# A change to a kernel

A Trainium2 kernel in raw Bass. Each change is traced through the code before it is run; then its result is given, and at the end why.

## The inputs

From the reference program:

~~~python
kernel_name = 'mk_adj_resnorm_d2_adj_r2_90fb25'
~~~

The reference program's inputs, by name, type and shape:

~~~text
x: float32 [64, 128, 128]
adj: float32 [128, 128]
L0_gnn_Wg0: float32 [128, 128]
L0_gnn_bg0: float32 [128]
L0_gnn_Wg1: float32 [128, 128]
L0_gnn_bg1: float32 [128]
L0_gnn_Wih: float32 [4, 512, 128]
L0_gnn_Whh: float32 [4, 512, 128]
L0_gnn_bih: float32 [4, 512]
L0_gnn_bhh: float32 [4, 512]
L1_gnn_W: float32 [128, 384]
~~~

## The kernel

This version passes the check below. Parts that the changes do not touch are left out, as marked.

~~~python
from contextlib import ExitStack
import concourse.bass as bass
from concourse import mybir
ALU = mybir.AluOpType
ACT = mybir.ActivationFunctionType
AX_X = mybir.AxisListType.X
F32 = mybir.dt.float32
F32R = mybir.dt.float32r
BF16 = mybir.dt.bfloat16
BATCH, STEPS, DIM = 64, 128, 128
P = 128
GB = 4
GROUPS = BATCH // GB
HEADS = 4
HEAD_DIM = DIM // HEADS
MAX_SKIP = 4
EPS = 1e-5
MASKED = -1e30
QUARTERS = (0, 1, 2, 3)
# ... lines 20 to 44 stand in the diff
    after = (p + 1, 0) if last else (p, pair + 1)
    order = [(p, pair, step, side) for step in range(1, p - 1) for side in range(2)]
    order.append((p, pair, p - 1, 0))
    if not final:
        order.append((*after, 0, 0))
    order.append((p, pair, p - 1, 1))
    if not final:
        order.append((*after, 0, 1))
# ... lines 53 to 67 stand in the diff
def reach(engine, semaphore, count):
    if not isinstance(count, int) or count > 0:
        engine.wait_ge(semaphore, count)
def build(nc, x, adj, Wg0, bg0, Wg1, bg1, Wih, Whh, bih, bhh, Wqkv, out):
    x_groups = x.rearrange("(g b) t d -> g t b d", b=GB)
    out_groups = out.rearrange("(g b) t d -> g t b d", b=GB)
    with ExitStack() as ctx:
        def sem(name):
            return ctx.enter_context(nc.semaphore(name))
        def sb(stack, name, shape, dtype=F32):
            return stack.enter_context(nc.sbuf_tensor(name, shape, dtype))
        bank = ctx.enter_context(nc.psum_tensor("bank", [P, 8, 512], F32))
        ident = sb(ctx, "ident", [P, P])
        ident_bf = sb(ctx, "ident_bf", [P, P], BF16)
        mask = sb(ctx, "mask", [P, 1, P], BF16)
        wqkv = sb(ctx, "wqkv", [P, 3 * DIM])
# ... lines 84 to 97 stand in the diff
        wg0 = sb(gcn_mem, "wg0", [P, DIM])
        wg1 = sb(gcn_mem, "wg1", [P, DIM])
        bg0_rows = sb(gcn_mem, "bg0_rows", [P, DIM])
        bg1_rows = sb(gcn_mem, "bg1_rows", [P, DIM])
        bias0 = sb(gcn_mem, "bias0", [P, 1, DIM])
        bias1 = sb(gcn_mem, "bias1", [P, 1, P])
        raw = state[:].rearrange("k t b -> k (t b)")[:, 0:2 * MAX_SKIP * 4 * P].rearrange(
            "k (w p q r) -> k w p q r", w=2, p=MAX_SKIP, q=4)
        wih_raw, whh_raw = raw[:, 0], raw[:, 1]
        b_raw = sb(gcn_mem, "b_raw", [4 * MAX_SKIP, 2, P])
        b_sum = sb(gcn_mem, "b_sum", [4 * MAX_SKIP, P])
        ax = [sb(gcn_mem, f"ax{q}", [P, GB * STEPS]) for q in range(2)]
        pre0 = [sb(gcn_mem, f"pre0{q}", [P, GB, DIM]) for q in range(2)]
        h0 = [sb(gcn_mem, f"h0{q}", [P, GB, DIM]) for q in range(2)]
# ... lines 112 to 121 stand in the diff
        gate = [[sb(step_mem, f"gate{q}{k}", [P, N]) for k in QUARTERS] for q in range(2)]
        in_cell = [sb(step_mem, f"in_cell{q}", [P, N]) for q in range(2)]
# ... lines 124 to 127 left out
        hid_lo = [sb(step_mem, f"hid_lo{q}", [P, N], F32R) for q in range(2)]
        step_mem.close()
# ... lines 130 to 143 stand in the diff
        z = [sb(attn_mem, f"z{q}", [P, GB, DIM]) for q in range(2)]
        res = [sb(attn_mem, f"res{q}", [P, GB, DIM]) for q in range(2)]
# ... lines 146 to 161 stand in the diff
        x_in = [sem(f"x_in{q}") for q in range(2)]
        zeroed, ident_made, ident_bf_made = sem("zeroed"), sem("ident_made"), sem("ident_bf_made")
# ... lines 164 to 166 left out
        ah_mm, ah_copied, hw_mm, pre1_done, hi1_done, lo1_done = (
            sem(s) for s in ("ah_mm", "ah_copied", "hw_mm", "pre1_done", "hi1_done", "lo1_done"))
        wT_mm, w_hi_done, w_lo_done = sem("wT_mm"), sem("w_hi_done"), sem("w_lo_done")
        bias_sum, bias_mm, bias_done = sem("bias_sum"), sem("bias_mm"), sem("bias_done")
        gate1_mm, gate1_done, cell1_done, tanh1_done, hid1_done, hid1_hi_done, pass1_done = (
            sem(s) for s in ("gate1_mm", "gate1_done", "cell1_done", "tanh1_done", "hid1_done", "hid1_hi_done", "pass1_done"))
        gate_mm, gate_done = sem("gate_mm"), sem("gate_done")
        in_cell_done, kept_done = sem("in_cell_done"), sem("kept_done")
        cell_done, tanh_done, hid_done, hid_hi_done, job_done = (
            sem(s) for s in ("cell_done", "tanh_done", "hid_done", "hid_hi_done", "job_done"))
        hg_done, hgT_mm, y_done, bn1_done, mv1_done, rstd1_done, x1_done, x1_kept = (
            sem(s) for s in ("hg_done", "hgT_mm", "y_done", "bn1_done", "mv1_done", "rstd1_done", "x1_done", "x1_kept"))
# ... lines 179 to 184 left out
        stored = [sem(f"stored{q}") for q in range(2)]
        s_mm, max_done, exp_done, pT_mm, pT_done, pv_mm = (
# ... lines 187 to 202 stand in the diff
            with engine.Fori(0, (GROUPS - 4) // 2) as i:
                for side in range(2):
                    body(i * 2 + (4 + side), side)
            for g in range(GROUPS, GROUPS + 4):
                body(g, g % 2)
        def weight_quads(g):
# ... lines 209 to 215 stand in the diff
                start = 1 if p == 2 else 0
                if start:
                    for j in body_jobs(p, 0):
                        job(j)
                if LAST_PAIR[p] - start > 1:
                    with engine.Fori(start, LAST_PAIR[p]) as pair:
                        for j in body_jobs(p, pair):
                            job(j)
# ... lines 224 to 233 stand in the diff
                    body(i * 2 + (4 + side), side)
            for g in range(GROUPS - 2, GROUPS + 2):
                body(g, g % 2)
        def exists(g):
            return not isinstance(g, int) or 0 <= g < GROUPS
        block = ctx.enter_context(nc.Block())
        @block.sync
        def _(sp):
            sp.dma_start(adj_nat[:], adj).then_inc(adj_in, 16)
# ... lines 243 to 253 stand in the diff
                    load_x(i * 2 + (2 + q), q)
            def piece_loads(g, q):
                if exists(g + 2):
                    if isinstance(g, int) and g < 0:
                        sp.wait_ge(ax_mm, GROUPS)
                    reach(sp, y_done, g + 1)
                    sp.dma_start(xr[q][:], x_groups[g + 2]).then_inc(x_in[q], 16)
            def piece_keys(g, q):
                if exists(g + 1):
                    r = (q + 1) % 2
                    if isinstance(g, int) and g < 1:
                        sp.wait_ge(k_zeroed, r + 1)
                    sp.wait_ge(kT_done, g + 2)
                    reach(sp, s_mm, (g - 1) * GB + GB)
                    for h in range(HEADS):
                        rows = slice(h * HEAD_DIM, (h + 1) * HEAD_DIM)
                        sp.dma_start(k_diag[r][rows, :, h, :], kT[r][rows, :, :]).then_inc(k_in[r], 16)
            def piece_store(g, q):
                if exists(g - 2):
                    sp.wait_ge(res_done, g - 1)
                    sp.dma_start(out_groups[g - 2], res[q][:]).then_inc(stored[q], 16)
            def body(g, q):
# ... lines 276 to 282 stand in the diff
        def _(pool):
            pool.memset(ident[:], 0.0).then_inc(zeroed, 1)
            pool.wait_ge(zeroed, 1)
            pool.affine_select(out=ident[:], in_=ident[:], compare_op=ALU.not_equal, fill=1.0, base=0,
# ... lines 287 to 296 stand in the diff
                reach(pool, hgT_mm, g - 1)
                pool.tensor_copy(hg[q][:], state[:, :, bass.ds(g * GB, GB)].rearrange("k t b -> k b t")).then_inc(hg_done, 1)
            def rstd(g, q, mv, mv_done, var, var_done, rstd, rstd_done):
                if not exists(g):
                    return
                pool.wait_ge(mv_done, g + 1)
                pool.tensor_tensor(var[q][:], mv[q][:, :, 1], eps[:], ALU.add).then_inc(var_done, 1)
                pool.wait_ge(var_done, g + 1)
                pool.tensor_tensor(rstd[q][:], var[q][:], minus_half[:], ALU.pow).then_inc(rstd_done, 1)
            def keep_x1(g, q):
                if not exists(g):
                    return
                pool.wait_ge(x1_done, (g + 1) * GB)
# ... lines 310 to 319 stand in the diff
            pe.wait_ge(adj_in, 16)
            pe.transpose(bank[:, 0, 0:P], adj_nat[:], ident[:]).then_inc(prep_pe, 1)
            pe.wait_ge(prep_act, 1)
            pe.wait_ge(gcn_weights_in, 64)
# ... lines 324 to 333 stand in the diff
                pe.wait_ge(x_in[q], g * 8 + (16 - 8 * q))
                reach(pe, ax_copied, g)
                for b in range(GB):
                    mm = pe.matmul(bank[:, AX_BANK, b * P:(b + 1) * P], xr[q][:, b, :], adjT[:], start=True, stop=True)
                mm.then_inc(ax_mm, 1)
            def adj_h(g, q):
# ... lines 340 to 343 left out
                for b in range(GB):
                    mm = pe.matmul(bank[:, AH_BANK, b * P:(b + 1) * P], h0[q][:, b, :], adjT[:], start=True, stop=True)
                mm.then_inc(ah_mm, 1)
            def times_wg0(g, q):
# ... lines 348 to 351 left out
                for b in range(GB):
                    mm = pe.matmul(bank[:, XW_BANK, b * P:(b + 1) * P], ax[q][:, b * P:(b + 1) * P], wg0[:], start=True, stop=True)
                mm.then_inc(xw_mm, 1)
            def times_wg1(g, q):
# ... lines 356 to 358 left out
                reach(pe, pre1_done, g)
                pe.matmul(bank[:, HW_BANK, :], wg1[:], ah[q][:], start=True, stop=True).then_inc(hw_mm, 1)
            def pass1_gates(g, q):
# ... lines 362 to 373 stand in the diff
                    raw, p = quads[n][0], quads[n][3]
# ... lines 375 to 386 stand in the diff
                adj_x(g, q)
                turn_weights(g)
                pass1_gates(g - 3, r)
                adj_h(g - 1, r)
# ... lines 391 to 417 stand in the diff
                pe.wait_ge(hg_done, g + 1)
                reach(pe, x1T_done, g)
                for b in range(GB):
                    mm = pe.transpose(bank[:, HG_BANK, b * P:(b + 1) * P], hg[q][:, b, :], ident[:])
                mm.then_inc(hgT_mm, 1)
            def piece_x1T(g, q):
                if not exists(g):
                    return
                pe.wait_ge(x1_done, (g + 1) * GB)
                for b in range(GB):
                    mm = pe.transpose(bank[:, HG_BANK, b * P:(b + 1) * P], x1[q][:, b, :], ident[:])
                mm.then_inc(x1T_mm, 1)
            def piece_qk(g, q):
                if not exists(g):
                    return
                if isinstance(g, int) and g == 0:
                    pe.wait_ge(qkv_weights_in, 16)
                pe.wait_ge(x1T_done, g + 1)
                reach(pe, scaled_done, g - 2)
                pe.matmul(bank[:, K_BANK, :], wqkv[:, DIM:2 * DIM], x1T[q][:], start=True, stop=True).then_inc(k_mm, 1)
                reach(pe, v_done, g)
                pe.matmul(bank[:, Q_BANK, :], wqkv[:, 0:DIM], x1T[q][:], start=True, stop=True).then_inc(q_mm, 1)
            def piece_v(g, q):
                if not exists(g):
                    return
                pe.wait_ge(qT_done, g + 1)
                for b in range(GB):
                    mm = pe.matmul(bank[:, Q_BANK, b * P:(b + 1) * P], x1T[q][:, b * P:(b + 1) * P],
                                   wqkv[:, 2 * DIM:3 * DIM], start=True, stop=True)
                mm.then_inc(v_mm, 1)
            def piece_o(g, q):
# ... lines 449 to 452 left out
                for b in range(GB):
                    mm = pe.transpose(bank[:, K_BANK, b * P:(b + 1) * P], oT[q][:, b * P:(b + 1) * P], ident[:])
                mm.then_inc(o_mm, 1)
            def scores(g, q, b):
                if not exists(g):
                    return
                n = g * GB + b
                if b == 0:
# ... lines 461 to 466 stand in the diff
                pe.matmul(out_bank, qT[q][:, b * P:(b + 1) * P], k_diag[q][:, b, :, :], start=True, stop=False)
                pe.matmul(out_bank, ident_bf[:], mask[:].to_broadcast([P, HEADS, P]), start=False, stop=True).then_inc(s_mm, 1)
            def turn_probs(g, b):
# ... lines 470 to 474 left out
                for h in range(HEADS):
                    mm = pe.transpose(bank[:, PT_BANK[b % 2], h * P:(h + 1) * P], probs[b % 2][:, h, :], ident[:])
                mm.then_inc(pT_mm, 1)
            def values(g, q, b):
# ... lines 479 to 482 left out
                if b == 0:
                    pe.wait_ge(v_done, g + 1)
                    reach(pe, oT_done, g)
                for h in range(HEADS):
                    rows = slice(h * HEAD_DIM, (h + 1) * HEAD_DIM)
# ... lines 488 to 493 stand in the diff
                piece_x1T(g + 1, r)
                turn_probs(g - 1, 2)
# ... lines 496 to 503 left out
                piece_v(g + 1, r)
                values(g - 1, r, 3)
                scores(g, q, 3)
# ... lines 507 to 519 stand in the diff
            act.wait_ge(ident_made, 1)
            act.copy(ident_bf[:], ident[:]).then_inc(ident_bf_made, 1)
            def copy_ax(g, q):
# ... lines 523 to 526 left out
                act.copy(ax[q][:], bank[:, AX_BANK, :]).then_inc(ax_copied, 1)
# ... lines 528 to 533 left out
            def copy_ah(g, q):
# ... lines 535 to 538 left out
                act.copy(ah[q][:], bank[:, AH_BANK, :]).then_inc(ah_copied, 1)
            def relu1(g, q):
                if not exists(g):
                    return
                act.wait_ge(pre1_done, g + 1)
                reach(act, gate1_mm, (g - 1) * 3)
                act.activation(h1_hi[q][:], pre1[q][:], ACT.Relu).then_inc(hi1_done, 1)
            def pass1_gates(g, q):
                if not exists(g):
                    return
                for n, k in enumerate(gates_of(0)):
                    act.wait_ge(gate1_mm, g * 3 + (n + 1))
                    act.activation(gate1[q][n][:], bank[:, GATE1_BANK[n], :], GATE_FUNCTION[k],
                                   bias=gate_bias[:, k:k + 1]).then_inc(gate1_done, 1)
            def pass1_tanh(g, q):
# ... lines 554 to 556 left out
                act.activation(cell1_tanh[q][:], cell1[q][:], ACT.Tanh).then_inc(tanh1_done, 1)
            def split_weights(g):
                for n in weight_quads(g):
# ... lines 560 to 569 stand in the diff
                copy_ax(g, q)
                split_weights(g)
# ... lines 572 to 576 left out
            def job(j):
                p = j.p
                if not (isinstance(j.number, int) and j.number < 2):
# ... lines 580 to 590 stand in the diff
                act.wait_ge(x1T_mm, g + 1)
                reach(act, v_mm, g - 1)
                act.copy(x1T[q][:], bank[:, HG_BANK, :]).then_inc(x1T_done, 1)
            def copy_qT(g, q):
                if not exists(g):
                    return
                act.wait_ge(q_mm, g + 1)
                reach(act, s_mm, (g - 1) * GB)
                act.mul(qT[q][:], bank[:, Q_BANK, :], HEAD_DIM ** -0.5).then_inc(qT_done, 1)
            def copy_kT(g, q):
                if not exists(g):
                    return
                act.wait_ge(k_mm, g + 1)
                reach(act, k_in[q], g * 32 - 32 * q)
                act.copy(kT[q][:], bank[:, K_BANK, :].rearrange("k (b t) -> k b t", b=GB)).then_inc(kT_done, 1)
# ... lines 606 to 617 left out
            def copy_pT(g, b):
                if not exists(g):
                    return
                n = g * GB + b
# ... lines 622 to 627 stand in the diff
                exponentials(g, q, 0)
                copy_pT(g - 1, 2)
                exponentials(g, q, 1)
                copy_kT(g + 1, r)
                copy_qT(g + 1, r)
                copy_pT(g - 1, 3)
                exponentials(g, q, 2)
# ... lines 635 to 641 stand in the diff
            dve.tensor_scalar(mask[:, 0, :], adj_nat[:], 0.0, MASKED, ALU.is_equal, ALU.mult).then_inc(mask_made, 1)
            dve.wait_ge(prep_pe, 3)
# ... lines 644 to 646 left out
            dve.wait_ge(lstm_weights_in, 16 * 4)
            dve.tensor_tensor(b_sum[:], b_raw[:, 0, :], b_raw[:, 1, :], ALU.add).then_inc(bias_sum, 1)
            def add0(g, q):
# ... lines 650 to 653 left out
                dve.tensor_tensor(pre0[q][:], bank[:, XW_BANK, :].rearrange("t (b d) -> t b d", b=GB),
                                  bias0[:].to_broadcast([P, GB, DIM]), ALU.add).then_inc(pre0_done, 1)
            def add1(g, q):
# ... lines 657 to 660 left out
                dve.tensor_tensor(pre1[q][:].rearrange("k (b t) -> k b t", b=GB),
                                  bank[:, HW_BANK, :].rearrange("k (b t) -> k b t", b=GB),
                                  bias1[:].to_broadcast([P, GB, STEPS]), ALU.add).then_inc(pre1_done, 1)
# ... lines 664 to 669 left out
            def pass1_cell(g, q):
# ... lines 671 to 673 left out
                dve.tensor_tensor(cell1[q][:], gate1[q][0][:], gate1[q][1][:], ALU.mult).then_inc(cell1_done, 1)
            def group_states(buffer, g):
                return buffer[:, :, bass.ds(g * GB, GB)].rearrange("k t b -> k b t")
            def pass1_hidden(g, q):
# ... lines 678 to 680 left out
                dve.wait_ge(gate1_done, g * 3 + 3)
                dve.tensor_tensor(group_states(state, g), gate1[q][2][:].rearrange("k (b t) -> k b t", b=GB),
                                  cell1_tanh[q][:].rearrange("k (b t) -> k b t", b=GB), ALU.mult).then_inc(hid1_done, 1)
# ... lines 684 to 688 left out
            def pass1_lo(g, q):
# ... lines 690 to 692 left out
                dve.tensor_tensor(group_states(state_lo, g), group_states(state, g), group_states(state_hi, g).bitcast(F32),
                                  ALU.subtract).then_inc(pass1_done, 1)
            def split_weights(g):
# ... lines 696 to 702 stand in the diff
                add1(g - 2, q)
                pass1_hi(g - 4, q)
# ... lines 705 to 711 left out
            def job(j):
# ... lines 713 to 715 left out
                dve.wait_ge(gate_done, j.gates + 2)
                if j.step == 0:
                    dve.tensor_tensor(c, i_, g_, ALU.mult).then_inc(cell_done, 1)
                else:
                    new = columns(in_cell[j.turn], p)
                    dve.tensor_tensor(new, i_, g_, ALU.mult).then_inc(in_cell_done, 1)
                    dve.wait_ge(gate_done, j.gates + 3)
                    dve.tensor_tensor(c, f_, c, ALU.mult).then_inc(kept_done, 1)
                    dve.wait_ge(in_cell_done, j.later + 1)
                    dve.wait_ge(kept_done, j.later + 1)
                    dve.tensor_tensor(c, c, new, ALU.add).then_inc(cell_done, 1)
                if j.step == p - 1:
                    full, hi, lo = (window(s, j) for s in (state, state_hi, state_lo))
                else:
# ... lines 730 to 740 stand in the diff
                n = g * GB + b
                dve.wait_ge(s_mm, n + 1)
                reach(dve, exp_done, n - 1)
                dve.tensor_reduce(neg_max[b % 2][:], bank[:, S_BANK[b % 2], :].rearrange("i (h j) -> i h j", h=HEADS),
                                  AX_X, ALU.max, negate=True).then_inc(max_done, 1)
            def partial_stats(source, stats, bn_done):
                for b in range(GB):
                    last = dve.bn_stats(stats[:, b, :], source[:, b, :])
                last.then_inc(bn_done, 1)
            def mean_var(g, stats, mv, mv_done):
                if not exists(g):
                    return
                for b in range(GB):
                    last = dve.bn_aggr(mv[:, b, :], stats[:, b, :])
                last.then_inc(mv_done, 1)
# ... lines 756 to 758 left out
            def residual1(g, q):
                if not exists(g):
                    return
                dve.wait_ge(hgT_mm, g + 1)
                dve.wait_ge(x_in[q], g * 8 + (16 - 8 * q) + 16 * (GROUPS // 2))
                reach(dve, x1_done, (g - 1) * GB)
                dve.tensor_tensor(y[q][:], bank[:, HG_BANK, :].rearrange("t (b d) -> t b d", b=GB), xr[q][:],
                                  ALU.add).then_inc(y_done, 1)
                dve.wait_ge(y_done, g + 1)
                partial_stats(y[q], stats1[q], bn1_done)
            def norm1(g, q):
                if not exists(g):
                    return
                dve.wait_ge(rstd1_done, g + 1)
                reach(dve, x1_kept, g - 1)
                reach(dve, x1T_mm, g - 1)
                for b in range(GB):
                    dve.tensor_scalar(x1[q][:, b, :], y[q][:, b, :], mv1[q][:, b, 0:1], rstd1[q][:, b:b + 1],
                                      ALU.subtract, ALU.mult).then_inc(x1_done, 1)
            def copy_v(g, q):
                if not exists(g):
                    return
                dve.wait_ge(v_mm, g + 1)
                reach(dve, pv_mm, (g - 1) * GB)
                dve.tensor_copy(v[q][:], bank[:, Q_BANK, :].rearrange("t (b d) -> t b d", b=GB)).then_inc(v_done, 1)
# ... lines 784 to 793 left out
            def residual2(g, q):
# ... lines 795 to 803 left out
                dve.tensor_tensor(z[q][:], z[q][:], x1_all[:, bass.ds(g * GB, GB), :], ALU.add).then_inc(z_done, 1)
                dve.wait_ge(z_done, g + 1)
                partial_stats(z[q], stats2[q], bn2_done)
            def norm2(g, q):
# ... lines 808 to 810 left out
                reach(dve, stored[q], g * 8 - 8 * q)
                for b in range(GB):
# ... lines 813 to 818 stand in the diff
                reciprocal(g - 1, r)
                residual2(g - 2, q)
# ... lines 821 to 826 left out
                mean_var(g + 2, stats1[q], mv1[q], mv1_done)
                norm2(g - 2, q)
                copy_oT(g - 1, r)
# ... lines 830 to 836 stand in the diff
    import numpy as np
# ... lines 838 to 841 left out
    for name in _INPUTS:
        a = np.ascontiguousarray(inputs[name])
        arrays[f"in_{name}"] = a
        args.append(nc.dram_tensor(f"in_{name}", a.shape, mybir.dt.from_np(a.dtype), kind="ExternalInput").ap())
    args.append(nc.dram_tensor("out_dram", (BATCH, STEPS, DIM), F32, kind="ExternalOutput").ap())
# ... lines 847 to 849 left out
~~~

## The check

Each version is built for the chip and then run in the instruction-level simulator with its race detector on. The run must end, and the outputs must be finite and agree with the reference within bounds. A version can fail by a data race, a semaphore race, a deadlock, NaN or inf, wrong values, a read of memory that it has not written, or a refusal by the build. The simulator fills memory that was never written with NaN and refuses most reads of bytes that still belong to an earlier tile.

## Change 1, to the kernel above

~~~diff
--- before.py
+++ after.py
@@ -20,25 +20,28 @@
 GATE_I, GATE_F, GATE_G, GATE_O = QUARTERS
 GATE_FUNCTION = {GATE_I: ACT.Sigmoid, GATE_F: ACT.Sigmoid, GATE_G: ACT.Tanh, GATE_O: ACT.Sigmoid}
 WINDOWS = {p: STEPS // p for p in range(2, MAX_SKIP + 1)}
-CHUNK = {2: 8, 3: 7, 4: 8}
-PAIRS = {p: WINDOWS[p] // CHUNK[p] // 2 for p in CHUNK}
-assert all(PAIRS[p] * 2 * CHUNK[p] == WINDOWS[p] for p in CHUNK)
+CHUNK = {2: 8, 3: 8, 4: 16}
+PAIRS = {p: BATCH // CHUNK[p] // 2 for p in CHUNK}
+assert all(WINDOWS[p] * CHUNK[p] <= 512 and PAIRS[p] * 2 * CHUNK[p] == BATCH for p in CHUNK)
 def gates_of(step):
     return (GATE_I, GATE_G, GATE_O) if step == 0 else (GATE_I, GATE_G, GATE_F, GATE_O)
 class Job:
-    def __init__(self, p, pair, step, side, number, gates, later, turn, gates_of_last, distance):
+    def __init__(self, p, pair, step, side, number, gates, later, turn, gates_of_last, distance, unsplit, unsplit_then, final):
         self.p, self.pair, self.step, self.side = p, pair, step, side
         self.number, self.gates, self.later, self.turn = number, gates, later, turn
         self.gates_of_last = gates_of_last
-        self.before = number - distance + 1
+        self.final = final
+        self.split = number - unsplit
+        self.before = number - (distance - 1 + unsplit_then)
 LAST_PAIR = {p: PAIRS[p] - 1 for p in PAIRS}
 START = {2: (2, 6, 0)}
 for _p in range(3, MAX_SKIP + 1):
     START[_p] = tuple(n + PAIRS[_p - 1] * m for n, m in
                       zip(START[_p - 1], (2 * (_p - 1), 8 * (_p - 2) + 6, 2 * (_p - 2))))
-ALL_JOBS = 2 + sum(2 * p * PAIRS[p] for p in PAIRS) - 2
+ALL_JOBS = sum(2 * p * PAIRS[p] for p in PAIRS)
+ALL_GATES = sum((8 * (p - 1) + 6) * PAIRS[p] for p in PAIRS)
 def first_jobs():
-    return [Job(2, 0, 0, side, side, 3 * side, 0, side, 3, 1) for side in range(2)]
+    return [Job(2, 0, 0, side, side, 3 * side, 0, side, 3, 1, 0, 0, False) for side in range(2)]
 def body_jobs(p, pair):
     last = isinstance(pair, int) and pair == LAST_PAIR[p]
     final = last and p == MAX_SKIP
@@ -53,15 +56,20 @@
     place = {(0, 0): -3, (0, 1): -1}
     if p == 2 and isinstance(pair, int) and pair == 0:
         place = {(0, 0): -2, (0, 1): -1}
+    unsplit = 2 if final else 0
+    unsplit_at = {(0, 0): 1 if final else 0, (0, 1): unsplit}
     jobs0, gates0, later0 = START[p]
     gates, later, gates_of_last, jobs = 0, 0, 3, []
     for n, (p_, pair_, step, side) in enumerate(order):
         distance = n - place[step - 1, side] if step > 0 else 1
         jobs.append(Job(p_, pair_, step, side, pair * (2 * p) + (jobs0 + n), pair * (8 * (p - 1) + 6) + (gates0 + gates),
-                        pair * (2 * (p - 1)) + (later0 + later), n % 2, gates_of_last, distance))
+                        pair * (2 * (p - 1)) + (later0 + later), n % 2, gates_of_last, distance,
+                        unsplit, unsplit_at.get((step - 1, side), 0), final))
         if step > 0:
-            place[step, side] = n
+            place[step, side], unsplit_at[step, side] = n, unsplit
             later += 1
+        if p_ == MAX_SKIP and step == p_ - 1:
+            unsplit += 1
         gates_of_last = len(gates_of(step))
         gates += gates_of_last
     return jobs
@@ -84,14 +92,33 @@
         xr = [sb(ctx, f"xr{q}", [P, GB, DIM]) for q in range(2)]
         state = sb(ctx, "state", [P, STEPS, BATCH])
         k_diag = [sb(ctx, f"k_diag{q}", [P, GB, HEADS, STEPS]) for q in range(2)]
+        gate_bias = sb(ctx, "gate_bias", [P, 4 * MAX_SKIP])
+        pass1_mem = ExitStack()
+        h1_lo = [sb(pass1_mem, f"h1_lo{q}", [P, GB * STEPS], F32R) for q in range(2)]
+        gate1 = [[sb(pass1_mem, f"gate1{q}{k}", [P, GB * STEPS]) for k in range(3)] for q in range(2)]
+        cell1 = [sb(pass1_mem, f"cell1{q}", [P, GB * STEPS]) for q in range(2)]
+        cell1_tanh = [sb(pass1_mem, f"cell1_tanh{q}", [P, GB * STEPS]) for q in range(2)]
+        pass1_mem.close()
+        hg = [sb(ctx, f"hg{q}", [P, GB, STEPS]) for q in range(2)]
+        y = [sb(ctx, f"y{q}", [P, GB, DIM]) for q in range(2)]
+        x1 = [sb(ctx, f"x1{q}", [P, GB, DIM]) for q in range(2)]
+        x1T = [sb(ctx, f"x1T{q}", [P, GB * STEPS]) for q in range(2)]
+        qT = [sb(ctx, f"qT{q}", [P, GB * STEPS]) for q in range(2)]
+        kT = [sb(ctx, f"kT{q}", [P, GB, STEPS]) for q in range(2)]
+        v = [sb(ctx, f"v{q}", [P, GB, DIM]) for q in range(2)]
+        stats1 = [sb(ctx, f"stats1{q}", [P, GB, 6]) for q in range(2)]
+        mv1 = [sb(ctx, f"mv1{q}", [P, GB, 2]) for q in range(2)]
+        var1 = [sb(ctx, f"var1{q}", [P, GB]) for q in range(2)]
+        rstd1 = [sb(ctx, f"rstd1{q}", [P, GB]) for q in range(2)]
+        minus_half = sb(ctx, "minus_half", [P, GB])
+        eps = sb(ctx, "eps", [P, GB])
         lstm_mem = ExitStack()
+        wih_hi = sb(lstm_mem, "wih_hi", [P, MAX_SKIP, 4, P], F32R)
+        wih_lo = sb(lstm_mem, "wih_lo", [P, MAX_SKIP, 4, P], F32R)
+        whh_hi = sb(lstm_mem, "whh_hi", [P, MAX_SKIP - 1, 4, P], F32R)
+        whh_lo = sb(lstm_mem, "whh_lo", [P, MAX_SKIP - 1, 4, P], F32R)
         state_hi = sb(lstm_mem, "state_hi", [P, STEPS, BATCH], F32R)
         state_lo = sb(lstm_mem, "state_lo", [P, STEPS, BATCH], F32R)
-        wih_hi = sb(lstm_mem, "wih_hi", [P, MAX_SKIP, 4, P], F32R)
-        wih_lo = sb(lstm_mem, "wih_lo", [P, MAX_SKIP, 4, P], F32R)
-        whh_hi = sb(lstm_mem, "whh_hi", [P, MAX_SKIP, 4, P], F32R)
-        whh_lo = sb(lstm_mem, "whh_lo", [P, MAX_SKIP, 4, P], F32R)
-        gate_bias = sb(lstm_mem, "gate_bias", [P, 4 * MAX_SKIP])
         gcn_mem = ExitStack()
         adj_nat = sb(gcn_mem, "adj_nat", [P, P])
         adjT = sb(gcn_mem, "adjT", [P, P])
@@ -112,10 +139,6 @@
         ah = [sb(gcn_mem, f"ah{q}", [P, GB * STEPS]) for q in range(2)]
         pre1 = [sb(gcn_mem, f"pre1{q}", [P, GB * STEPS]) for q in range(2)]
         h1_hi = [sb(gcn_mem, f"h1_hi{q}", [P, GB * STEPS], F32R) for q in range(2)]
-        h1_lo = [sb(gcn_mem, f"h1_lo{q}", [P, GB * STEPS], F32R) for q in range(2)]
-        gate1 = [[sb(gcn_mem, f"gate1{q}{k}", [P, GB * STEPS]) for k in range(3)] for q in range(2)]
-        cell1 = [sb(gcn_mem, f"cell1{q}", [P, GB * STEPS]) for q in range(2)]
-        cell1_tanh = [sb(gcn_mem, f"cell1_tanh{q}", [P, GB * STEPS]) for q in range(2)]
         gcn_mem.close()
         step_mem = ExitStack()
         N = 512
@@ -130,14 +153,7 @@
         lstm_mem.close()
         attn_mem = ExitStack()
         ctx.enter_context(attn_mem)
-        hg = [sb(attn_mem, f"hg{q}", [P, GB, STEPS]) for q in range(2)]
-        y = [sb(attn_mem, f"y{q}", [P, GB, DIM]) for q in range(2)]
-        x1 = [sb(attn_mem, f"x1{q}", [P, GB, DIM]) for q in range(2)]
         x1_all = sb(attn_mem, "x1_all", [P, BATCH, DIM])
-        x1T = [sb(attn_mem, f"x1T{q}", [P, GB * STEPS]) for q in range(2)]
-        qT = [sb(attn_mem, f"qT{q}", [P, GB * STEPS]) for q in range(2)]
-        kT = [sb(attn_mem, f"kT{q}", [P, GB, STEPS]) for q in range(2)]
-        v = [sb(attn_mem, f"v{q}", [P, GB, DIM]) for q in range(2)]
         probs = [sb(attn_mem, f"probs{q}", [P, HEADS, STEPS]) for q in range(2)]
         probsT = [sb(attn_mem, f"probsT{q}", [P, HEADS, STEPS]) for q in range(2)]
         oT = [sb(attn_mem, f"oT{q}", [P, GB * STEPS]) for q in range(2)]
@@ -146,16 +162,10 @@
         neg_max = [sb(attn_mem, f"neg_max{q}", [P, HEADS]) for q in range(2)]
         den = [sb(attn_mem, f"den{q}", [P, GB * HEADS]) for q in range(2)]
         rden = [sb(attn_mem, f"rden{q}", [P, GB * HEADS, 1]) for q in range(2)]
-        stats1 = [sb(attn_mem, f"stats1{q}", [P, GB, 6]) for q in range(2)]
-        mv1 = [sb(attn_mem, f"mv1{q}", [P, GB, 2]) for q in range(2)]
-        var1 = [sb(attn_mem, f"var1{q}", [P, GB]) for q in range(2)]
-        rstd1 = [sb(attn_mem, f"rstd1{q}", [P, GB]) for q in range(2)]
         stats2 = [sb(attn_mem, f"stats2{q}", [P, GB, 6]) for q in range(2)]
         mv2 = [sb(attn_mem, f"mv2{q}", [P, GB, 2]) for q in range(2)]
         var2 = [sb(attn_mem, f"var2{q}", [P, GB]) for q in range(2)]
         rstd2 = [sb(attn_mem, f"rstd2{q}", [P, GB]) for q in range(2)]
-        minus_half = sb(attn_mem, "minus_half", [P, GB])
-        eps = sb(attn_mem, "eps", [P, GB])
         half_made, var1_done, var2_done = sem("half_made"), sem("var1_done"), sem("var2_done")
         adj_in, gcn_weights_in, lstm_weights_in = sem("adj_in"), sem("gcn_weights_in"), sem("lstm_weights_in")
         qkv_weights_in = sem("qkv_weights_in")
@@ -187,16 +197,16 @@
             sem(s) for s in ("s_mm", "max_done", "exp_done", "pT_mm", "pT_done", "pv_mm"))
         QUADS = 2 * MAX_SKIP - 1
         quads = [(wih_raw, wih_hi, wih_lo, p) for p in range(MAX_SKIP)] + \
-                [(whh_raw, whh_hi, whh_lo, p) for p in range(1, MAX_SKIP)]
+                [(whh_raw, whh_hi, whh_lo, p) for p in range(MAX_SKIP - 1)]
         def columns(buffer, p):
-            return buffer[:, 0:CHUNK[p] * BATCH].rearrange("k (w b) -> k w b", b=BATCH)
+            return buffer[:, 0:WINDOWS[p] * CHUNK[p]].rearrange("k (w b) -> k w b", b=CHUNK[p])
         def window(buffer, j):
             n, p = CHUNK[j.p], j.p
             part = buffer[:, 0:WINDOWS[p] * p, :].rearrange("k (w s) b -> k w s b", s=p)
-            return part[:, bass.ds(j.pair * (2 * n) + j.side * n, n), j.step, :]
+            return part[:, :, j.step, bass.ds(j.pair * (2 * n) + j.side * n, n)]
         HG_BANK, Q_BANK, K_BANK, O_BANK = 0, 1, 2, 3
         S_BANK, PT_BANK = (4, 5), (6, 7)
-        AX_BANK, XW_BANK, AH_BANK, HW_BANK, GATE1_BANK, W_BANK = 0, 1, 2, 3, (4, 5, 6), 7
+        AX_BANK, XW_BANK, AH_BANK, HW_BANK, GATE1_BANK, W_BANK = 0, 1, 2, 3, (4, 5, 6), (7, 4, 5, 6)
         def graph_schedule(engine, body):
             for g in range(4):
                 body(g, g % 2)
@@ -209,7 +219,7 @@
             if not isinstance(g, int) or g > 2:
                 return ()
             return ((0, 1), (2, 3, 4), (5, 6))[g]
-        def lstm_schedule(engine, job):
+        def lstm_schedule(engine, job, between):
             for j in first_jobs():
                 job(j)
             for p in range(2, MAX_SKIP + 1):
@@ -224,10 +234,12 @@
                 else:
                     for j in body_jobs(p, start):
                         job(j)
-                for j in body_jobs(p, LAST_PAIR[p]):
+                for n, j in enumerate(body_jobs(p, LAST_PAIR[p])):
                     job(j)
-        def attention_schedule(engine, body):
-            for g in range(-2, 4):
+                    if p == MAX_SKIP:
+                        between(n)
+        def attention_schedule(engine, body, first):
+            for g in range(first, 4):
                 body(g, g % 2)
             with engine.Fori(0, (GROUPS - 6) // 2) as i:
                 for side in range(2):
@@ -243,11 +255,9 @@
             def load_x(g, q):
                 reach(sp, ax_mm, g - 1)
                 sp.dma_start(xr[q][:], x_groups[g]).then_inc(x_in[q], 16)
-            load_x(0, 0)
-            sp.dma_start(wg0[:], Wg0).then_inc(gcn_weights_in, 16)
             sp.dma_start(bg0_rows[:], bg0.partition_broadcast(P)).then_inc(gcn_weights_in, 16)
             sp.dma_start(bg1_rows[:], bg1.partition_broadcast(P)).then_inc(gcn_weights_in, 16)
-            sp.dma_start(wg1[:], Wg1).then_inc(gcn_weights_in, 16)
+            load_x(0, 0)
             load_x(1, 1)
             with sp.Fori(0, GROUPS // 2 - 1) as i:
                 for q in range(2):
@@ -276,7 +286,7 @@
                 piece_loads(g, q)
                 piece_keys(g, q)
                 piece_store(g, q)
-            attention_schedule(sp, body)
+            attention_schedule(sp, body, -2)
             for q in range(2):
                 sp.wait_ge(stored[q], 16 * GROUPS // 2)
         @block.gpsimd
@@ -287,10 +297,10 @@
                                pattern=[[-1, P]], channel_multiplier=1).then_inc(ident_made, 1)
             for q in range(2):
                 pool.memset(k_diag[q][:], 0.0).then_inc(k_zeroed, 1)
-            pool.wait_ge(job_done, ALL_JOBS)
             pool.memset(minus_half[:], -0.5).then_inc(half_made, 1)
             pool.memset(eps[:], EPS).then_inc(half_made, 1)
             pool.wait_ge(half_made, 2)
+            pool.wait_ge(hid_done, START[MAX_SKIP][0] + 2 * (MAX_SKIP - 2) + 1)
             def gather_state(g, q):
                 if not exists(g):
                     return
@@ -310,10 +320,15 @@
                 pool.tensor_copy(x1_all[:, bass.ds(g * GB, GB), :], x1[q][:]).then_inc(x1_kept, 1)
             def body(g, q):
                 gather_state(g + 2, q)
+                if isinstance(g, int) and g == -1:
+                    rstd(g + 2, q, mv1, mv1_done, var1, var1_done, rstd1, rstd1_done)
+                    pool.wait_ge(hid_done, ALL_JOBS)
+                    keep_x1(g + 1, (q + 1) % 2)
+                    return
                 keep_x1(g + 1, (q + 1) % 2)
                 rstd(g - 2, q, mv2, mv2_done, var2, var2_done, rstd2, rstd2_done)
                 rstd(g + 2, q, mv1, mv1_done, var1, var1_done, rstd1, rstd1_done)
-            attention_schedule(pool, body)
+            attention_schedule(pool, body, -2)
         @block.tensor
         def _(pe):
             pe.wait_ge(ident_made, 1)
@@ -324,10 +339,10 @@
             pe.matmul(bank[:, 1, 0:P], adjT[:], bg0_rows[:], start=True, stop=True).then_inc(prep_pe, 1)
             pe.matmul(bank[:, 3, 0:P], bg1_rows[:], adjT[:], start=True, stop=True).then_inc(prep_pe, 1)
             pe.wait_ge(prep_dve, 2)
-            def product(out_bank, p, k, hi, lo, x_hi, x_lo, first, last):
-                pe.matmul(out_bank, lo[:, p - 1, k, :], x_hi, start=first, stop=False)
-                pe.matmul(out_bank, hi[:, p - 1, k, :], x_lo, start=False, stop=False)
-                return pe.matmul(out_bank, hi[:, p - 1, k, :], x_hi, start=False, stop=last)
+            def product(out_bank, hi, lo, x_hi, x_lo, first, last):
+                pe.matmul(out_bank, lo, x_hi, start=first, stop=False)
+                pe.matmul(out_bank, hi, x_lo, start=False, stop=False)
+                return pe.matmul(out_bank, hi, x_hi, start=False, stop=last)
             def adj_x(g, q):
                 if not exists(g):
                     return
@@ -362,12 +377,12 @@
                 if not exists(g):
                     return
                 if isinstance(g, int) and g == 0:
-                    pe.wait_ge(w_lo_done, 1)
+                    pe.wait_ge(w_lo_done, QUADS)
                     pe.wait_ge(bias_done, 1)
                 pe.wait_ge(lo1_done, g + 1)
                 reach(pe, gate1_done, g * 3)
                 for n, k in enumerate(gates_of(0)):
-                    product(bank[:, GATE1_BANK[n], :], 1, k, wih_hi, wih_lo, h1_hi[q][:], h1_lo[q][:], True,
+                    product(bank[:, GATE1_BANK[n], :], wih_hi[:, 0, k, :], wih_lo[:, 0, k, :], h1_hi[q][:], h1_lo[q][:], True,
                             True).then_inc(gate1_mm, 1)
             def turn_weights(g):
                 for n in weight_quads(g):
@@ -375,12 +390,12 @@
                     if n == 0:
                         pe.wait_ge(lstm_weights_in, 16 * 4)
                         pe.wait_ge(bias_sum, 1)
-                        pe.transpose(bank[:, W_BANK, 0:4 * MAX_SKIP], b_sum[:],
+                        pe.transpose(bank[:, W_BANK[0], 0:4 * MAX_SKIP], b_sum[:],
                                      ident[0:4 * MAX_SKIP, 0:4 * MAX_SKIP]).then_inc(bias_mm, 1)
                         pe.wait_ge(bias_done, 1)
-                    reach(pe, w_lo_done, n)
+                    reach(pe, w_lo_done, n - 3)
                     for k in QUARTERS:
-                        mm = pe.transpose(bank[:, W_BANK, k * P:(k + 1) * P], raw[:, p, k, :], ident[:])
+                        mm = pe.transpose(bank[:, W_BANK[n % 4], k * P:(k + 1) * P], raw[:, p, k, :], ident[:])
                     mm.then_inc(wT_mm, 1)
             def graph_body(g, q):
                 r = (q + 1) % 2
@@ -391,27 +406,35 @@
                 times_wg0(g, q)
                 times_wg1(g - 1, r)
             graph_schedule(pe, graph_body)
-            pe.wait_ge(w_lo_done, QUADS)
-            pe.wait_ge(pass1_done, GROUPS)
             def job(j):
                 p = j.p
-                if isinstance(j.pair, int) and j.pair == 0 and j.step == 0 and p > 2:
-                    pe.wait_ge(job_done, START[p][0] - 2 * (p - 1))
-                if not (isinstance(j.number, int) and j.number < 2):
+                whole = isinstance(j.number, int)
+                if whole and j.number == 0:
+                    pe.wait_ge(pass1_done, 4)
+                    pe.wait_ge(pre1_done, GROUPS)
+                if whole and j.number == 1:
+                    pe.wait_ge(gate1_done, 3 * GROUPS)
+                if whole and j.number == 3:
+                    pe.wait_ge(pass1_done, GROUPS)
+                if j.final and j.step == 1 and j.side == 0:
+                    pe.wait_ge(gate_done, j.gates)
+                if not (whole and j.number < 2) and not j.final:
                     pe.wait_ge(gate_done, j.gates - j.gates_of_last)
                 x_hi, x_lo = (window(s, j) for s in (state_hi, state_lo))
                 gates = gates_of(j.step)
-                outs = {k: columns(bank[:, j.turn * 4 + k, :], p) for k in gates}
-                for k in gates:
-                    mm = product(outs[k], p, k, wih_hi, wih_lo, x_hi, x_lo, True, j.step == 0)
+                outs = {k: columns(bank[:, (4 if j.final else j.turn * 4) + k, :], p) for k in gates}
+                for n, k in enumerate(gates):
+                    if j.final and not (j.step == 1 and j.side == 0):
+                        pe.wait_ge(gate_done, j.gates - j.gates_of_last + n + 1)
+                    mm = product(outs[k], wih_hi[:, p - 1, k, :], wih_lo[:, p - 1, k, :], x_hi, x_lo, True, j.step == 0)
                     if j.step == 0:
                         mm.then_inc(gate_mm, 1)
                 if j.step > 0:
                     pe.wait_ge(job_done, j.before)
                     h_hi, h_lo = (columns(s[j.side], p) for s in (hid_hi, hid_lo))
                     for k in gates:
-                        product(outs[k], p, k, whh_hi, whh_lo, h_hi, h_lo, False, True).then_inc(gate_mm, 1)
-            lstm_schedule(pe, job)
+                        product(outs[k], whh_hi[:, p - 2, k, :], whh_lo[:, p - 2, k, :], h_hi, h_lo, False,
+                                True).then_inc(gate_mm, 1)
             def piece_hgT(g, q):
                 if not exists(g):
                     return
@@ -461,6 +484,7 @@
                     pe.wait_ge(k_in[q], g * 32 + (64 - 32 * q))
                 reach(pe, exp_done, n - 1)
                 if isinstance(g, int) and g == 0 and b == 0:
+                    pe.wait_ge(gate_done, ALL_GATES)
                     pe.wait_ge(mask_made, 1)
                     pe.wait_ge(ident_bf_made, 1)
                 out_bank = bank[:, S_BANK[b % 2], :].rearrange("i (h j) -> i h j", h=HEADS)
@@ -488,6 +512,17 @@
                     mm = pe.matmul(bank[rows, O_BANK, b * P:(b + 1) * P], v[q][:, b, rows], probsT[b % 2][:, h, :],
                                    start=True, stop=True)
                 mm.then_inc(pv_mm, 1)
+            def between(n):
+                if n == 0:
+                    piece_hgT(0, 0)
+                if n == 2:
+                    piece_x1T(0, 0)
+                if n == 3:
+                    piece_hgT(1, 1)
+                    piece_qk(0, 0)
+                if n == 4:
+                    piece_v(0, 0)
+            lstm_schedule(pe, job, between)
             def body(g, q):
                 r = (q + 1) % 2
                 scores(g, q, 0)
@@ -507,13 +542,17 @@
                 turn_probs(g, 1)
                 piece_o(g - 1, r)
                 values(g, q, 0)
-            attention_schedule(pe, body)
+            attention_schedule(pe, body, 0)
         @block.scalar
         def _(act):
-            act.dma_start(wih_raw, Wih.rearrange("p (q r) k -> r p q k", r=P)).then_inc(lstm_weights_in, 16)
-            act.dma_start(whh_raw, Whh.rearrange("p (q r) k -> r p q k", r=P)).then_inc(lstm_weights_in, 16)
+            act.dma_start(wg0[:], Wg0).then_inc(gcn_weights_in, 16)
+            act.dma_start(wg1[:], Wg1).then_inc(gcn_weights_in, 16)
             act.dma_start(b_raw[:, 0, :], bih.rearrange("p (q r) -> (p q) r", r=P)).then_inc(lstm_weights_in, 16)
             act.dma_start(b_raw[:, 1, :], bhh.rearrange("p (q r) -> (p q) r", r=P)).then_inc(lstm_weights_in, 16)
+            act.wait_ge(x_in[0], 16)
+            act.dma_start(wih_raw, Wih.rearrange("p (q r) k -> r p q k", r=P)).then_inc(lstm_weights_in, 16)
+            act.dma_start(whh_raw[:, 0:MAX_SKIP - 1], Whh[1:MAX_SKIP].rearrange("p (q r) k -> r p q k", r=P)).then_inc(
+                lstm_weights_in, 16)
             act.dma_start(wqkv[:], Wqkv).then_inc(qkv_weights_in, 16)
             act.wait_ge(prep_pe, 1)
             act.copy(adjT[:], bank[:, 0, 0:P]).then_inc(prep_act, 1)
@@ -560,10 +599,10 @@
                     hi, p = quads[n][1], quads[n][3]
                     if n == 0:
                         act.wait_ge(bias_mm, 1)
-                        act.copy(gate_bias[:], bank[:, W_BANK, 0:4 * MAX_SKIP]).then_inc(bias_done, 1)
+                        act.copy(gate_bias[:], bank[:, W_BANK[0], 0:4 * MAX_SKIP]).then_inc(bias_done, 1)
                         act.wait_ge(bias_done, 1)
                     act.wait_ge(wT_mm, n + 1)
-                    act.copy(hi[:, p, :, :], bank[:, W_BANK, :].rearrange("k (q r) -> k q r", q=4)).then_inc(w_hi_done, 1)
+                    act.copy(hi[:, p, :, :], bank[:, W_BANK[n % 4], :].rearrange("k (q r) -> k q r", q=4)).then_inc(w_hi_done, 1)
             def graph_body(g, q):
                 r = (q + 1) % 2
                 relu1(g - 2, q)
@@ -580,11 +619,10 @@
                     act.wait_ge(hid_done, j.number - 1)
                 for n, k in enumerate(gates_of(j.step)):
                     act.wait_ge(gate_mm, j.gates + (n + 1))
-                    act.activation(columns(gate[j.turn][k], p), columns(bank[:, j.turn * 4 + k, :], p), GATE_FUNCTION[k],
+                    act.activation(columns(gate[j.turn][k], p), columns(bank[:, (4 if j.final else j.turn * 4) + k, :], p), GATE_FUNCTION[k],
                                    bias=gate_bias[:, 4 * (p - 1) + k:4 * (p - 1) + k + 1]).then_inc(gate_done, 1)
                 act.wait_ge(cell_done, j.number + 1)
                 act.activation(columns(cell_tanh[j.turn], p), columns(cell[j.side], p), ACT.Tanh).then_inc(tanh_done, 1)
-            lstm_schedule(act, job)
             def copy_x1T(g, q):
                 if not exists(g):
                     return
@@ -622,6 +660,13 @@
                 act.wait_ge(pT_mm, n + 1)
                 reach(act, pv_mm, n - 1)
                 act.copy(probsT[b % 2][:], bank[:, PT_BANK[b % 2], :].rearrange("j (h i) -> j h i", h=HEADS)).then_inc(pT_done, 1)
+            def between(n):
+                if n == 2:
+                    copy_x1T(0, 0)
+                if n == 3:
+                    copy_kT(0, 0)
+                    copy_qT(0, 0)
+            lstm_schedule(act, job, between)
             def body(g, q):
                 r = (q + 1) % 2
                 copy_x1T(g + 1, r)
@@ -635,7 +680,7 @@
                 copy_pT(g, 0)
                 exponentials(g, q, 3)
                 copy_pT(g, 1)
-            attention_schedule(act, body)
+            attention_schedule(act, body, 0)
         @block.vector
         def _(dve):
             dve.wait_ge(adj_in, 16)
@@ -696,7 +741,7 @@
                 for n in weight_quads(g):
                     _, hi, lo, p = quads[n]
                     dve.wait_ge(w_hi_done, n + 1)
-                    dve.tensor_tensor(lo[:, p, :, :], bank[:, W_BANK, :].rearrange("k (q r) -> k q r", q=4),
+                    dve.tensor_tensor(lo[:, p, :, :], bank[:, W_BANK[n % 4], :].rearrange("k (q r) -> k q r", q=4),
                                       hi[:, p, :, :].bitcast(F32), ALU.subtract).then_inc(w_lo_done, 1)
             def graph_body(g, q):
                 r = (q + 1) % 2
@@ -730,11 +775,12 @@
                     full, hi, lo = (columns(s[j.side], p) for s in (hid, hid_hi, hid_lo))
                 dve.wait_ge(tanh_done, j.number + 1)
                 dve.tensor_tensor(full, o_, columns(cell_tanh[j.turn], p), ALU.mult).then_inc(hid_done, 1)
+                if p == MAX_SKIP and j.step == p - 1:
+                    return
                 dve.wait_ge(hid_done, j.number + 1)
                 dve.tensor_copy(hi, full).then_inc(hid_hi_done, 1)
-                dve.wait_ge(hid_hi_done, j.number + 1)
+                dve.wait_ge(hid_hi_done, j.split + 1)
                 dve.tensor_tensor(lo, full, hi.bitcast(F32), ALU.subtract).then_inc(job_done, 1)
-            lstm_schedule(dve, job)
             def maximum(g, b):
                 if not exists(g):
                     return
@@ -813,6 +859,21 @@
                     last = dve.tensor_scalar(res[q][:, b, :], z[q][:, b, :], mv2[q][:, b, 0:1], rstd2[q][:, b:b + 1],
                                              ALU.subtract, ALU.mult)
                 last.then_inc(res_done, 1)
+            def between(n):
+                if n == 0:
+                    residual1(0, 0)
+                    dve.wait_ge(bn1_done, 1)
+                    mean_var(0, stats1[0], mv1[0], mv1_done)
+                if n == 1:
+                    norm1(0, 0)
+                if n == 3:
+                    residual1(1, 1)
+                    dve.wait_ge(bn1_done, 2)
+                    mean_var(1, stats1[1], mv1[1], mv1_done)
+                if n == 4:
+                    copy_v(0, 0)
+                    norm1(1, 1)
+            lstm_schedule(dve, job, between)
             def body(g, q):
                 r = (q + 1) % 2
                 maximum(g, 0)
@@ -830,7 +891,7 @@
                 maximum(g, 3)
                 copy_v(g + 1, r)
                 norm1(g + 2, q)
-            attention_schedule(dve, body)
+            attention_schedule(dve, body, 0)
 _INPUTS = ("x", "adj", "L0_gnn_Wg0", "L0_gnn_bg0", "L0_gnn_Wg1", "L0_gnn_bg1", "L0_gnn_Wih", "L0_gnn_Whh",
            "L0_gnn_bih", "L0_gnn_bhh", "L1_gnn_W")
 def kernel(**inputs):
~~~

### Trace

1. Hunks in order.
   - CHUNK becomes {2: 8, 3: 8, 4: 16} batch columns. Job gains `split`, `final`, `unsplit_then`; ALL_JOBS is redone and ALL_GATES is new.
   - body_jobs tracks unsplit jobs.
   - `gate_bias`, hg through v, stats1 through rstd1, minus_half and eps move to ctx. A closed `pass1_mem` sits under them. whh shrinks to three slices.
   - h1_lo, gate1, cell1, cell1_tanh leave gcn_mem; attn_mem loses the moved names.
   - whh quads are 0..2; `window` slices batch; W_BANK is (7, 4, 5, 6).
   - Schedules gain `between` and `first`.
   - SP/ACT DMAs are reordered; pool waits on hid_done.
   - PE: new waits, final jobs in banks 4..7, attention pieces between final jobs.
   - ACT and DVE follow. The last p=4 hidden skips its split.

2. Counts. WINDOWS is 64, 42, 32, so columns are 512, 336, 512. PAIRS is 4, 4, 2. START[3] = (18, 62, 8), START[4] = (42, 150, 24). ALL_JOBS = 16+24+16 = 56; ALL_GATES = 56+88+60 = 204. p=4 pair 0 holds jobs 42..49, the final body 50..55. The final body's first `j.gates` is 180, and six jobs of four gates reach 204. The counts agree.

3. Does a later pass read batches that an earlier pass has not finished? The removed wait was `job_done, START[p][0] - 2 * (p - 1)`. p=3 pair 0 reads batches 0..15, written by p=2 pair 0 long before. p=4 pair 1, side 1 (job 49) reads batches 48..63, written by p=3 pair 3, last job 40. Job 48 has already made PE run `pe.wait_ge(job_done, j.before)`, far past 41. Closed.

4. First jobs. Job 0 (batches 0..7) and job 1 (8..15) need groups 0..3: `pass1_done, 4`. Job 3 starts batch 16 and has `pass1_done, GROUPS`. Could job 0's gate tiles overwrite live gcn_mem? The first ACT write waits for gate_mm, which follows all PE graph matmuls in program order; `pre1_done, GROUPS` and lo1_done precede it, and gate1/cell1 no longer live there. No conflict shows.

5. Weights. Quad n uses bank W_BANK[n % 4], last used by n-4; `reach(pe, w_lo_done, n - 3)` covers it. Gate banks 4..6 open to pass 1 only after `w_lo_done, QUADS`, which also frees raw before pass1_hidden writes state. Whh[1:4] goes to raw slots 0..2, hence whh_hi slots 0..2, read at p-2: right weights. gcn_weights_in still totals 64, with two loads on each queue, and `pe.wait_ge(gcn_weights_in, 64)` takes the full total.

6. Final banks. Job 49 held banks 4, 6 and 7; job 50 waits `gate_done, j.gates` = 180, so both halves are read out. Later final jobs wait `j.gates - j.gates_of_last + n + 1`, one bank at a time in gate order. HG_BANK 0, Q_BANK 1 and K_BANK 2 are then free, and S_BANK waits for ALL_GATES.

7. Could `between` hang? Pool gathers group 0 after hid_done 47, i.e. job 46 = (4, 0, 3, 0), covering batches 0..15. PE hgT(0) after job 50 feeds DVE residual1(0). Pool rstd(0) feeds norm1(0) after job 51. PE x1T(0) after job 52 feeds ACT copy_x1T. PE then runs hgT(1) and qk(0), ACT kT and qT, PE v(0), DVE copy_v. Pool does rstd(1) before waiting for all 56 jobs, so norm1(1) is not held by that wait. Each wait's producer is earlier; no cycle is visible.

8. Split counts. Jobs (4, 0, 3, 0) and (4, 0, 3, 1) issue neither hid_hi_done nor job_done. In the final body unsplit is 2, so job 50 waits hid_hi_done 50-2+1 = 49: 48 earlier split jobs plus itself. Its `before` for step (0, 0) subtracts one, for (0, 1) two. Job 47 follows one unsplit job (46), so its cumulative count is 47: job 50 has 50-(3-1+1) = 47. Correct.

9. Overlay lifetimes. pass1_mem is 12 × 2048 = 24576 B per partition. hg, y, x1, x1T, qT, kT are six × 4096 = 24576 B, so the early memsets of minus_half and eps land above it. x1_all covers the weights and 4096 B of state_hi; keep_x1 follows hid_done 56.

10. Does the space fit? The moved names now sit below lstm_mem and step_mem. Bytes per partition:
   - ctx: ident 512, ident_bf 256, mask 256, wqkv 1536, xr 4096, state 32768, k_diag 16384, gate_bias 64, hg..v 28672; statistics 192+64+32+32+16+16 = 352. Sum 84896.
   - lstm_mem: wih 16384, whh 12288, state_hi and state_lo 65536. Sum 94208, running 179104.
   - gcn_mem: adj_nat, adjT 1024; wg0, wg1 1024; bias rows 1024; bias0, bias1 1024; b_raw 1024; b_sum 512; six pairs of 4096 = 24576. Sum 30208, peak 209312.
   - step_mem: gate 16384, in_cell 4096, hid_lo 4096. Four declarations are left out, but `cell[j.side]`, `cell_tanh[j.turn]`, `hid` and `hid_hi` are used as distinct pairs at up to 512 fp32 columns: 16384. Sum 40960, peak 220064.

11. The limit. The Trainium skill's SBUF page gives 224 KiB active, less 16 KiB descriptor scratch: about 208 KiB = 212992 B. The step peak exceeds that by 7072 B. The earlier form peaked in gcn_mem: 55808 + 98368 + 54784 = 208960 B, which fits; its step peak was 55808 + 98368 + 40960 = 195136 B. So the move of 28 KiB into ctx crosses the line. Does a close give the bytes back? step_mem opens after `gcn_mem.close()`, so gcn_mem is already excluded; lstm_mem closes only after hid_lo. Apart from `pass1_mem`, whose bytes the sum also leaves out, nothing else frees space. The construction of `nc` is left out; a smaller scratch there would raise the limit towards 229376 B, in which case it could fit.

12. Weighing. Ordering, counts and bank reuse close on the printed lines. The fault that stands is allocation of step_mem, at build time before anything runs, and certain if the usual scratch is reserved. The forecast is a refusal for lack of SBUF space; the doubt is the unseen construction of `nc`.

Verdict before the run: the build refuses it (chance of passing: 36 in 100).

### Result

The version was refused by the build.

~~~text
AssertionError: ran out of SBUF while allocating tensor hid_hi0 (dt.float32r[128, 512]); need 2048B, have 864B (base=228480, top=229344)
  line 908, in kernel: build(nc, *args)
  line 150, in build: hid_hi = [sb(step_mem, f"hid_hi{q}", [P, N], F32R) for q in range(2)]
  line 86, in sb: return stack.enter_context(nc.sbuf_tensor(name, shape, dtype))
~~~

## Trying a fix

Steps 10 and 11 found it: `hid_hi0` needs 2048 B at base=228480 below top=229344, and `hid_lo` follows, so the step peak is 7328 B over. Late side-1 tiles must leave `ctx`; `h1_lo` must then leave `pass1_mem`, which may not outgrow the tiles above it.

~~~diff
--- before.py
+++ after.py
@@ -95,5 +95,4 @@
         gate_bias = sb(ctx, "gate_bias", [P, 4 * MAX_SKIP])
         pass1_mem = ExitStack()
-        h1_lo = [sb(pass1_mem, f"h1_lo{q}", [P, GB * STEPS], F32R) for q in range(2)]
         gate1 = [[sb(pass1_mem, f"gate1{q}{k}", [P, GB * STEPS]) for k in range(3)] for q in range(2)]
         cell1 = [sb(pass1_mem, f"cell1{q}", [P, GB * STEPS]) for q in range(2)]
@@ -103,8 +102,8 @@
         y = [sb(ctx, f"y{q}", [P, GB, DIM]) for q in range(2)]
         x1 = [sb(ctx, f"x1{q}", [P, GB, DIM]) for q in range(2)]
-        x1T = [sb(ctx, f"x1T{q}", [P, GB * STEPS]) for q in range(2)]
-        qT = [sb(ctx, f"qT{q}", [P, GB * STEPS]) for q in range(2)]
-        kT = [sb(ctx, f"kT{q}", [P, GB, STEPS]) for q in range(2)]
-        v = [sb(ctx, f"v{q}", [P, GB, DIM]) for q in range(2)]
+        x1T = [sb(ctx, "x1T0", [P, GB * STEPS])]
+        qT = [sb(ctx, "qT0", [P, GB * STEPS])]
+        kT = [sb(ctx, "kT0", [P, GB, STEPS])]
+        v = [sb(ctx, "v0", [P, GB, DIM])]
         stats1 = [sb(ctx, f"stats1{q}", [P, GB, 6]) for q in range(2)]
         mv1 = [sb(ctx, f"mv1{q}", [P, GB, 2]) for q in range(2)]
@@ -140,4 +139,5 @@
         pre1 = [sb(gcn_mem, f"pre1{q}", [P, GB * STEPS]) for q in range(2)]
         h1_hi = [sb(gcn_mem, f"h1_hi{q}", [P, GB * STEPS], F32R) for q in range(2)]
+        h1_lo = [sb(gcn_mem, f"h1_lo{q}", [P, GB * STEPS], F32R) for q in range(2)]
         gcn_mem.close()
         step_mem = ExitStack()
@@ -167,4 +167,8 @@
         var2 = [sb(attn_mem, f"var2{q}", [P, GB]) for q in range(2)]
         rstd2 = [sb(attn_mem, f"rstd2{q}", [P, GB]) for q in range(2)]
+        x1T.append(sb(attn_mem, "x1T1", [P, GB * STEPS]))
+        qT.append(sb(attn_mem, "qT1", [P, GB * STEPS]))
+        kT.append(sb(attn_mem, "kT1", [P, GB, STEPS]))
+        v.append(sb(attn_mem, "v1", [P, GB, DIM]))
         half_made, var1_done, var2_done = sem("half_made"), sem("var1_done"), sem("var2_done")
         adj_in, gcn_weights_in, lstm_weights_in = sem("adj_in"), sem("gcn_weights_in"), sem("lstm_weights_in")
~~~

The step peak drops 8192 B, leaving about 864 B; `gcn_mem` stays below it. `pass1_mem` becomes 20480 B, exactly hg through v0, so the statistics and weights stay clear. The four side-1 tiles overlay state_hi and state_lo, but are first written in `body(0, 0)`, after the last gate matmuls; `h1_lo` is read by the same matmuls as `h1_hi`. The main doubt is a race or count fault that the refusal hid. Chance of passing: 77 in 100.

The patched version passed the check.

The run confirms that the patched version builds and passes; it was not run on a chip. The patch cures the shortage: it gives up the `ctx` homes of four side-1 tiles, used only from `body(0, 0)` on, and returns `h1_lo` to `gcn_mem`. In the forecast, "read by the same matmuls" is false: `product` reads `h1_lo` in one matmul, `h1_hi` in the other two. No run tested a hunk alone.

## Why change 1 failed

The rule is the allocator's: every tile in an open scope counts, used yet or not. Tiles moved into `ctx` lie beneath `lstm_mem` and `step_mem`, so they add to the LSTM peak; `pass1_mem.close()` only lets them reuse pass 1's bytes. Before the change all of them but `gate_bias`, which already counted in `lstm_mem`, opened in `attn_mem`, after `lstm_mem.close()`, and that protected the passing kernel.

On a chip. The build refuses this version, so no program exists and nothing reaches a chip.

The trace in hindsight. The verdict of a refusal was right. Steps 10 and 11 decided it: the `step_mem` sum of 220064 B against 212992 B, 7072 B over. Recounted, both sums hold. The message's figures yield 256 B more: base holds 228480 − (220064 − 8192) = 16608 B beyond the counted tiles, 224 B more than the 16 KiB scratch of the SBUF page, and top is 32 B under 229376 B.

Step 10 inferred four left-out declarations; the message confirms `hid_hi0` as float32r [128, 512], and the other three remain inferred. Step 11's open doubt over a smaller scratch is settled against a fit. Step 1 is wrong on one tile: `gate_bias` is opened before `pass1_mem`, so that scope does not sit under it; the sums are not affected. Steps 3 to 8, on ordering and counts, were not reached in the refused version; the patched version keeps those lines and passed.

To carry over. When a change moves tiles into an outer scope, total every scope that now stacks on top of them, here `step_mem` as well as `gcn_mem`, in bytes per partition against the usable SBUF.
